# A change to a kernel

A Trainium2 kernel in raw Bass. Each change is traced through the code before it is run; then its result is given, and at the end why.

## The inputs

From the reference program:

~~~python
kernel_name = 'mk_vit_tower_cls_d2_tok_img768_r4_c0331a'
~~~

The reference program's inputs, by name, type and shape:

~~~text
x: float32 [4, 3, 64, 64]
cls_tok: float32 [1, 1, 192]
L0_tok_W0: float32 [64, 48]
L0_tok_b0: float32 [64]
L0_tok_W1: float32 [64, 192]
L0_tok_b1: float32 [64]
L0_tok_W2: float32 [64, 768]
L0_tok_b2: float32 [64]
L0_tok_Wf: float32 [192, 192]
L0_tok_bf: float32 [192]
L0_tok_idx0: int32 [4096]
L0_tok_idx1: int32 [1024]
L0_tok_idx2: int32 [256]
L0_attn_sc_token: float32 [1, 196, 192]
L0_attn_W_qkv: float32 [192, 576]
L0_attn_W_proj: float32 [192, 192]
L0_attn_b_proj: float32 [192]
L0_ffn_phi: float32 [192, 32, 32]
L0_ffn_scale: float32 [1]
L0_ffn_w1: float32 [32, 192, 768]
L0_ffn_b1: float32 [32, 768]
L0_ffn_w2: float32 [32, 768, 192]
L0_ffn_b2: float32 [32, 192]
L1_attn_w_in: float32 [576, 192]
L1_attn_b_in: float32 [576]
L1_attn_w_sf: float32 [576, 3]
L1_attn_b_sf: float32 [576]
L1_attn_h: float32 [48, 512]
L1_attn_norm_w: float32 [192]
L1_attn_w_out: float32 [192, 192]
L1_attn_b_out: float32 [192]
L1_ffn_router_w: float32 [192, 8]
L1_ffn_wi: float32 [8, 192, 768]
L1_ffn_wo: float32 [8, 768, 192]
~~~

## The kernel

This version passes the check below. Parts that the changes do not touch are left out, as marked.

~~~python
from contextlib import ExitStack
import concourse.bass as bass
from concourse import mybir
STAGES = 5
P = 128
B = 4
D = 192
DC = 2
DK = D // DC
NP_ = 256
JT = NP_ // P
TAIL = B * JT
NT = TAIL + 1
L = NP_ + 1
QUAD = 32
LN_EPS = 1e-5
# ... lines 17 to 23 left out
def bc(ap, axis, n):
    v = ap.unsqueeze(axis)
    return v.broadcast_to([*v.shape[:axis], n, *v.shape[axis + 1:]])
class Core:
    def __init__(self, nc, ctx):
        self.nc, self.ctx = nc, ctx
        self.in_stage, self.stage_sems = False, []
        self.ps = ctx.enter_context(nc.psum_tensor("banks", [P, 8, 512], F32))
        self.ident = self.sb("ident", [P, P])
        self.h = self.sb("h", [P, NT, D])
        self.xn = self.sb("xn", [P, NT, D])
        self.xt = self.sb("xt", [DK, DC, NT * P])
        self.stats = self.sb("stats", [P, NT, 6])
        self.mv = self.sb("mv", [P, NT, 2])
        self.veps = self.sb("veps", [P, NT])
        self.half = self.sb("half", [P, NT])
        self.rs = self.sb("rs", [P, NT])
        self.ones = self.sb("ones", [P, P])
        self.s_half, self.s_ones = self.sem("half_ready"), self.sem("ones_ready")
        self.preload = []
        self.s_ident = self.sem("ident_loaded")
    def sb(self, name, shape, dt=F32, ctx=None):
        return (ctx or self.ctx).enter_context(self.nc.sbuf_tensor(name, shape, dt))
    def sem(self, name):
        s = self.nc.alloc_semaphore(name=name)
        if self.in_stage:
            self.stage_sems.append(s)
        return s
class Norm:
    def __init__(self, k, tag):
        self.k = k
        self.stats = k.sem(f"{tag}_norm_stats")
        self.moments = k.sem(f"{tag}_norm_moments")
        self.veps = k.sem(f"{tag}_norm_veps")
        self.rstd = k.sem(f"{tag}_norm_rstd")
        self.normed = k.sem(f"{tag}_norm_normed")
        self.turned = k.sem(f"{tag}_norm_turned")
        self.xt_ready = k.sem(f"{tag}_norm_xt_ready")
    def vector(self, dve):
        k = self.k
        for t in range(NT):
            dve.bn_stats(k.stats[:, t, :], k.h[:, t, :]).then_inc(self.stats, 1)
        for t in range(NT):
            dve.wait_ge(self.stats, t + 1)
            dve.bn_aggr(k.mv[:, t, :], k.stats[:, t, :]).then_inc(self.moments, 1)
        dve.wait_ge(self.moments, NT)
        dve.tensor_scalar(k.veps[:, :], k.mv[:, :, 1], LN_EPS, None, ALU.add).then_inc(self.veps, 1)
        dve.wait_ge(self.rstd, 1)
        for t in range(NT):
            dve.tensor_scalar(k.xn[:, t, :], k.h[:, t, :], k.mv[:, t, 0:1], k.rs[:, t:t + 1],
                              ALU.subtract, ALU.mult).then_inc(self.normed, 1)
    def gpsimd(self, pool):
        k = self.k
        pool.wait_ge(self.veps, 1)
        pool.tensor_tensor(k.rs[:, :], k.veps[:, :], k.half[:, :], ALU.pow).then_inc(self.rstd, 1)
    def tensor(self, pe, src_ready=None):
        k = self.k
        src_ready = src_ready or self.normed
        for t in range(NT):
            pe.wait_ge(src_ready, t + 1)
            for c in range(DC):
                at = (t % 2) * 2 * P + c * P
                mm = pe.transpose(k.ps[0:DK, t // 2, at:at + P], k.xn[:, t, c * DK:(c + 1) * DK],
                                  k.ident[:, :])
            mm.then_inc(self.turned, 1)
    def scalar(self, act):
        k = self.k
        for g in range((NT + 1) // 2):
            n = min(2, NT - 2 * g)
            act.wait_ge(self.turned, 2 * g + n)
            act.activation(
                k.xt[:, :, 2 * g * P:(2 * g + n) * P].rearrange("p c (t q) -> p t c q", t=n),
                k.ps[0:DK, g, 0:2 * n * P].rearrange("p (t c q) -> p t c q", t=n, c=DC),
                ACT.Copy).then_inc(self.xt_ready, 1)
NORM_BANKS = (NT + 1) // 2
# ... lines 99 to 102 left out
def stage_tok(k, a):
    nc, ps = k.nc, k.ps
    with ExitStack() as st:
        def sb(name, shape, dt=F32):
            return k.sb(name, shape, dt, st)
# ... lines 108 to 124 left out
        x2t = sb("x2t", [48, 2, B, P])
        y0t = sb("y0t", [E_TOK, B * NP_])
        y1t = sb("y1t", [E_TOK, B * 64])
# ... lines 128 to 133 stand in the diff
        cls_in = k.sem("tok_cls_loaded")
        got = [k.sem(f"tok_gathered{i}") for i in range(3)]
        got0 = [got[0], k.sem("tok_gathered0b")]
# ... lines 137 to 144 left out
        with nc.Block() as block:
            @block.sync
            def _(sp):
                sp.dma_start(idx2[:, :], a["idx2"]).then_inc(idx_in, 16)
# ... lines 149 to 154 stand in the diff
                sp.dma_start(tb[:, :], a["tb"]).then_inc(w_in, 16)
                sp.dma_start(wf[:, :, :], a["twf"]).then_inc(w_in, 16)
                sp.dma_start(up1[:, :], a["up1"]).then_inc(w_in, 16)
# ... lines 158 to 161 left out
                for b in range(B):
                    sp.dma_start(k.h[QUAD * b:QUAD * b + 1, TAIL, :], a["cls"]).then_inc(cls_in, 16)
                for dst, src, loaded in k.preload:
                    sp.dma_start(dst, src).then_inc(loaded, 16)
                sp.wait_ge(cls_in, 16 * B)
            @block.gpsimd
            def _(pool):
                pool.memset(k.h[:, TAIL, :], 0.0).then_inc(cls_zero, 1)
                pool.memset(k.half[:, :], -0.5).then_inc(k.s_half, 1)
                pool.memset(k.ones[:, :], 1.0).then_inc(k.s_ones, 1)
                pool.wait_ge(idx_in, 48)
                for j in range(2):
                    pool.indirect_dma_start(g2[:, j, :], None, a["x2"],
                                            bass.IndirectOffsetOnAxis(ap=idx2[:, j:j + 1], axis=0)
                                            ).then_inc(got[2], 16)
                for j in range(8):
# ... lines 178 to 183 stand in the diff
                                            ).then_inc(got0[j // G_TOK], 16)
# ... lines 185 to 190 stand in the diff
                        mm = pe.transpose(ps[0:48, j, b * P:(b + 1) * P],
                                          g2[:, j, b * 48:(b + 1) * 48], k.ident[:, :])
                    mm.then_inc(tr2, 1)
                pe.wait_ge(w_in, 16 * (7 + B))
                pe.wait_ge(xt2, 2)
                for g in range(G_TOK):
                    mm = pe.matmul(ps[0:E_TOK, 2, 0:64].rearrange("p (b t) -> p b t", b=B),
# ... lines 198 to 209 stand in the diff
                mm.then_inc(tr1, 1)
                pe.wait_ge(xt1, 1)
                for c in range(2):
                    mm = pe.matmul(ps[0:E_TOK, 2, 256:512].rearrange("p (b t) -> p b t", b=B),
# ... lines 214 to 219 stand in the diff
                mm.then_inc(zm1, 1)
                for i in range(2):
                    pe.wait_ge(by0, i + 1)
                    for b in range(B):
                        mm = pe.transpose(ps[0:48, i, b * P:(b + 1) * P],
                                          g0b[:, i, b, :], k.ident[:, :])
# ... lines 226 to 232 left out
                for t in range(TAIL):
                    b, j = t // JT, t % JT
                    out = ps[:, (3, 4, 6, 7)[b], j * D:(j + 1) * D]
                    pe.wait_ge(yr0[b // 2], 1)
                    pe.matmul(out, y0t[:, t * P:(t + 1) * P], wf[:, 0, :], start=True, stop=False)
                    pe.matmul(out, up1[:, j * P:(j + 1) * P], z1[:, b, :], start=False, stop=False)
                    pe.matmul(out, up2[:, j * P:(j + 1) * P], z2[:, b, :], start=False,
# ... lines 240 to 249 stand in the diff
                                   ps[0:16, 3 + i, 0:2 * D], ACT.Copy).then_inc(zr2, 1)
                act.wait_ge(zm1, 1)
                for i in range(2):
                    act.activation(z1[0:64, 2 * i:2 * i + 2, :].rearrange("p b d -> p (b d)"),
                                   ps[0:64, 6 + i, 0:2 * D], ACT.Copy).then_inc(zr1, 1)
                act.wait_ge(ym0, 2)
                act.activation(y0t[:, 512:1024], ps[0:E_TOK, 5, :], ACT.Identity,
                               bias=tb[:, 0:1]).then_inc(yr0[1], 1)
            @block.vector
            def _(dve):
                dve.wait_ge(ym2, 1)
                dve.tensor_scalar(y2t[:, :], ps[0:E_TOK, 2, 0:64], tb[:, 2:3], None,
                                  ALU.add).then_inc(yr2, 1)
# ... lines 263 to 269 left out
                dve.tensor_scalar(y1t[:, :], ps[0:E_TOK, 2, 256:512], tb[:, 1:2], None,
                                  ALU.add).then_inc(yr1, 1)
# ... lines 272 to 282 left out
                dve.tensor_scalar(y0t[:, 0:512], ps[0:E_TOK, 2, :], tb[:, 0:1], None,
                                  ALU.add).then_inc(yr0[0], 1)
                for b in range(B):
# ... lines 286 to 291 stand in the diff
        @block.sync
        def _(sp):
            for b in range(B):
                sp.dma_start(out[b, 1:L, :].rearrange("(j p) d -> p j d", p=P),
                             k.h[:, JT * b:JT * (b + 1), :]).then_inc(stored, 16)
                sp.dma_start(out[b, 0:1, :], k.h[QUAD * b:QUAD * b + 1, TAIL, :]).then_inc(stored, 16)
            sp.wait_ge(stored, 16 * 2 * B)
HEADS = 12
DH = D // HEADS
# ... lines 301 to 304 left out
VW = QUAD
K_TILES = ((0, P), (P, P), (2 * P, 99), (2 * P + 98, 99))
# ... lines 307 to 309 left out
def alloc_attn(k, a, st):
# ... lines 311 to 314 left out
    k.head_mask = k.sb("head_mask", [P, HC, QUAD], F32, st)
# ... lines 316 to 320 left out
    k.preload += [(dst, a[n], k.s_attn_w) for dst, n in (
# ... lines 322 to 326 left out
def stage_attn(k, a):
    nc, ps = k.nc, k.ps
    with ExitStack() as st:
        def sb(name, shape, dt=F32):
            return k.sb(name, shape, dt, st)
# ... lines 332 to 349 left out
        norm = Norm(k, "attn")
# ... lines 351 to 358 left out
        scored_t, exped, cls_in, pv = (k.sem(f"attn_{n}") for n in ("scores_t", "exp", "cls_columns", "pv"))
# ... lines 360 to 364 left out
        with nc.Block() as block:
            @block.gpsimd
            def _(pool):
# ... lines 368 to 377 left out
                for n in range(CHUNKS):
                    b, c = n // HC, n % HC
                    for i in range(4):
# ... lines 381 to 386 left out
                        at = QUAD * b + 4 * c + g
# ... lines 388 to 396 left out
            def _(pe):
# ... lines 398 to 447 left out
                def scores(n, i):
# ... lines 449 to 451 left out
                    for q in range(2):
                        g = i % 2 * 2 + q
                        row = slice(QUAD * g, QUAD * g + DH)
# ... lines 455 to 467 left out
                def scores_t(n, i):
# ... lines 469 to 473 left out
                    for u in range(2):
                        at, kr = K_TILES[i % 2 * 2 + u]
# ... lines 476 to 506 left out
                def spread(n):
                    pe.wait_ge(rwide_r, n + 1)
                    for j in range(JT):
                        mm = pe.matmul(ps[:, 7, NP_ + j * P:NP_ + (j + 1) * P], rwide[:, n % 2, j, :],
                                       k.ident[:, :], start=True, stop=True)
                    mm.then_inc(rinv_b, 1)
# ... lines 513 to 528 left out
                for t in range(4):
                    at, kr = K_TILES[t]
# ... lines 531 to 560 left out
            def _(act):
                act.wait_ge(k.s_attn_w, 16 * N_ATTN_W)
                act.wait_ge(v3_m, 1)
                for c in range(HC):
                    act.wait_ge(ksc_m, c + 1)
                    act.activation(kt[:, c, :, L:NK], bc(ps[:, 5 + c, 0:SC], 1, B), ACT.Identity,
                                   bias=k.one_row[:, 0:1]).then_inc(ksc_r, 1)
# ... lines 568 to 580 left out
                for b in range(B):
                    for c in range(HC):
                        act.wait_ge(q_m, b * HC + c + 1)
                        act.activation(qt[:, c, b, :], ps[:, c, 0:L], ACT.Copy,
                                       scale=DH ** -0.5).then_inc(q_r, 1)
# ... lines 586 to 597 left out
                for n in range(CHUNKS):
                    for i in range(4):
# ... lines 600 to 603 left out
                        at = 2 + s % 2 * 2
# ... lines 605 to 613 left out
            def _(dve):
# ... lines 615 to 630 left out
                def negmax(n, i):
# ... lines 632 to 635 left out
                    at = QUAD * 2 * p + DH
# ... lines 637 to 647 left out
                for n in range(CHUNKS + 1):
                    for i in range(4):
# ... lines 650 to 656 left out
                        if i == 2 and n >= 1:
                            m = n - 1
                            dve.wait_ge(rinv_b, m + 1)
                            dve.tensor_tensor(ot[:, m // HC % 2, m % HC, :], oc[:, m % 2, 0:NP_],
                                              ps[:, 7, NP_:2 * NP_], ALU.mult).then_inc(ot_r, 1)
                        if i == 3 and n >= 1 and n % HC == 0:
# ... lines 663 to 665 left out
                            dve.tensor_tensor(hh, hh, ps[:, 7, 0:JT * D].rearrange("p (j d) -> p j d", j=JT),
                                              ALU.add).then_inc(h_r, 1)
# ... lines 668 to 672 left out
                dve.tensor_tensor(otc[:, :, 0:P:QUAD], clso[:, :, :].rearrange("p b c -> p c b"),
                                  rcls[:, :].rearrange("p (b c) -> p c b", b=B), ALU.mult).then_inc(otc_r, 1)
                dve.wait_ge(proj_c, 1)
                dve.tensor_tensor(k.h[:, TAIL, :], k.h[:, TAIL, :], ps[:, 5, 0:D],
                                  ALU.add).then_inc(h_r, 1)
def layout_attn(i):
# ... lines 679 to 681 left out
    def quarters(w):
        o = np.zeros((D, HEADS, QUAD), w.dtype)
        o[:, :, :DH] = w.reshape(D, HEADS, DH)
        return rows(o.reshape(D, HC * P))
    w = i["L0_attn_W_qkv"]
    wp = np.zeros((HC, HG4, QUAD, D), np.float32)
    wp[:, :, :DH] = i["L0_attn_W_proj"].reshape(HC, HG4, DH, D)
    wp[0, 0, DH] = i["L0_attn_b_proj"]
    mask = np.zeros((P, HC, QUAD), np.float32)
    for h in range(HEADS):
        mask[QUAD * (h % 4):QUAD * (h % 4) + DH, h // 4, h] = 1
    row = np.arange(P)
    sums = (row[:, None] == row[None, :] // QUAD * QUAD + DH).astype(np.float32)
    return {
        "wq": quarters(w[:, 0:D]), "wk": quarters(w[:, D:2 * D]), "wv": rows(w[:, 2 * D:]),
# ... lines 697 to 699 left out
        "one_row": (row % QUAD == DH).astype(np.float32).reshape(P, 1),
    }
EX = 32
SL = 32
ES = EX * SL
HID = 768
HJ = HID // P
R = P // SL
# ... lines 708 to 724 stand in the diff
        slots = k.sb("slots", [DK, DC, EX, B * SL], F32, st)
        cwt = k.sb("combine_t", [P, EC, NT * P], F32, st)
        cst = k.sb("expert_share_t", [EX, NT * P], F32, st)
        soft_dispatch(k, a, slots, cwt, cst)
        soft_experts(k, a, slots, cwt, cst)
# ... lines 730 to 747 stand in the diff
        se = sb("se", [P, NT, EX])
        fs = sb("fs", [P, NT, EX])
# ... lines 750 to 814 stand in the diff
                    if n >= 1:
                        pe.wait_ge(cwt_r, 2 * n)
                    for e in range(EC):
# ... lines 818 to 882 stand in the diff
                    act.activation(cst[:, c * 512:c * 512 + w], ps[0:EX, c, 0:w],
# ... lines 884 to 926 stand in the diff
                    dve.scalar_tensor_tensor(fs[:, t, :], f0[:, t, :], 1.0, se[:, t, :], ALU.mult,
                                             ALU.mult, accum_out=z[:, t:t + 1]).then_inc(fs_r, 1)
# ... lines 929 to 945 stand in the diff
        hid = k.sb("hid", [P, 2, HJ, P], F32, st)
        eo = k.sb("eo", [P, B, EC, D], F32, st)
        l1, gelu, l2, eo_r, used, comb, comb_c, added = (
            k.sem(f"soft_{n}") for n in ("layer1", "gelu", "layer2", "eo_ready", "weights_used",
                                         "combined", "combined_cls", "h_added"))
        FREE = R * B
        with nc.Block() as block:
            @block.sync
            def _(sp):
                with sp.Fori(1, EC) as i:
# ... lines 956 to 960 left out
            def _(pe):
                def layer1(i, r):
                    pe.wait_ge(k.s_w[r], i * 32 + 32)
                    for j in range(HJ):
                        for d in range(DC):
                            rhs = slots[:, d, ds(i * R + r, 1), :].rearrange("p e n -> p (e n)")
# ... lines 967 to 988 left out
                pe.wait_ge(eo_r, FREE + EX * B)
                for t in range(TAIL):
                    out = ps[:, t // 2, (t % 2) * D:(t % 2 + 1) * D]
                    col = slice(t * P, (t + 1) * P)
                    for e in range(EC):
                        pe.matmul(out, cwt[:, e, col], eo[:, t // JT, e, :], start=e == 0, stop=False)
                    pe.matmul(out, cst[:, col], k.b2[:, :], start=False, stop=True).then_inc(comb, 1)
                for b in range(B):
                    at = TAIL * P + QUAD * b
# ... lines 998 to 1002 left out
            def _(act):
                with act.Fori(0, EC) as i:
                    for r in range(R):
                        for j in range(HJ):
                            if j % 3 == 0:
                                act.wait_ge(l1, (i * R + r) * 2 + j // 3 + 1)
                            ins = act.activation(
                                hid[:, r % 2, j, :],
                                ps[:, 2 * (r % 2) + j // 3, (j % 3) * P:(j % 3 + 1) * P], ACT.Gelu,
                                bias=k.b1[:, ds(i * R + r, 1), j])
# ... lines 1013 to 1015 left out
            def _(dve):
# ... lines 1017 to 1043 left out
CH = 4
UC = 6
HG = 8
NG = NH // HG
# ... lines 1048 to 1051 left out
GP_ = HG // 2
HROWS = 2 * NG
RMS_EPS = 1e-6
class Mixer:
    def __init__(self, k, st):
        def sb(name, shape):
            return k.sb(f"hy_{name}", shape, F32, st)
        self.x0d = k.nc.dram_tensor("x0_rows", (2, DK, B, L), F32, kind="Internal").ap()
        self.x1, self.v = (sb(n, [P, JT, NH * B * CH]) for n in ("x1", "v"))
        self.x1c, self.vc = (sb(n, [P, CH * B]) for n in ("x1_cls", "v_cls"))
        self.band = sb("band", [P, 2, HG, BANDW])
        self.xrep = sb("x0_spread", [P, 2, GP_, L])
        self.hrow = sb("row", [P, L])
        self.own = sb("own_pair", [P, NG, 2])
        self.sel = sb("sel", [P, GP_, P])
        self.band_in = [k.sem(f"hy_band_loaded{r}") for r in range(2)]
        self.xrep_in = [k.sem(f"hy_x0_loaded{r}") for r in range(2)]
        self.const_in = k.sem("hy_mix_consts_loaded")
    def load_band(self, sp, a, g):
        sp.dma_start(self.band[:, g % 2, :, :], a["hband"][g]).then_inc(self.band_in[g % 2], 16)
    def load_x0(self, sp, g):
        for u in range(GP_):
            row = 2 * CH * (g * GP_ + u)
# ... lines 1075 to 1082 left out
def hyena_inputs(k, a, x):
    nc, ps = k.nc, k.ps
    with ExitStack() as st:
        def sb(name, shape, dt=F32):
            return k.sb(name, shape, dt, st)
# ... lines 1088 to 1095 left out
        norm = Norm(k, "hy")
# ... lines 1097 to 1100 left out
        with nc.Block() as block:
            @block.sync
            def _(sp):
# ... lines 1104 to 1119 left out
            def _(pool):
# ... lines 1121 to 1123 left out
            def _(pe):
# ... lines 1125 to 1141 left out
                def turn(q):
                    pe.wait_ge(c2, q + 1)
                    if q >= 3:
                        pe.wait_ge(xr, 2 * (q - 2))
                    for j in range(JT):
                        for b in range(B):
                            mm = pe.transpose(ps[:, 6 + j, b * DK:(b + 1) * DK],
                                              uc[:, q - 2, b, 1 + j * P:1 + (j + 1) * P],
                                              k.ident[0:DK, 0:DK])
                    mm.then_inc(tm, 1)
# ... lines 1152 to 1225 left out
    nc, ps = k.nc, k.ps
# ... lines 1227 to 1231 left out
        def sb(name, shape, dt=F32):
            return k.sb(name, shape, dt, st)
# ... lines 1234 to 1326 left out
                def squares(c):
                    pe.wait_ge(ysq_r, c + 1)
                    if c == 0:
                        pe.matmul(ps[:, MS, 0:NT], k.ident[:, :], zero[:, :], start=True, stop=False)
                    for t in range(JT):
                        pe.matmul(ps[:, MS, t * B:(t + 1) * B], ysq[:, c, 1 + t * P:1 + (t + 1) * P], image[:, :],
                                  start=False, stop=False)
                    pe.matmul(ps[:, MS, TAIL:NT], tail[:, :], ysq[:, c, 0:1], start=False,
                              stop=c == NG - 1).then_inc(ms_m, 1)
# ... lines 1336 to 1441 left out
    row = np.arange(P)
    spread = (lambda w: np.tile(w.reshape(NG, QUAD, -1).transpose(1, 0, 2), (B, 1, 1)))
# ... lines 1444 to 1470 left out
    nc, ps = k.nc, k.ps
    with ExitStack() as st:
        def sb(name, shape, dt=F32):
            return k.sb(name, shape, dt, st)
        rw = sb("router_w", [DK, DC, SE])
        tri = sb("before", [P, P])
# ... lines 1477 to 1508 left out
        norm = Norm(k, "switch")
# ... lines 1510 to 1517 left out
        xt_m, xt_r, h_m, h_a, h_v, ht_m, ht_a, ht_v, y_m, y_r, added = (
            k.sem(f"switch_{n}") for n in ("x_turned", "xt_ready", "layer1", "relu_left", "relu_right",
                                           "h_turned", "ht_left", "ht_right", "layer2", "y_ready", "added"))
# ... lines 1521 to 1585 left out
                def turn_x(i, r):
                    pe.wait_ge(xs_in[r], i * 16 + 16)
                    for d in range(DC):
                        mm = pe.transpose(ps[0:DK, 0, d * P:(d + 1) * P], xs[r][:, d * DK:(d + 1) * DK],
                                          k.ident[:, :])
                    mm.then_inc(xt_m, 1)
# ... lines 1592 to 1823 left out
~~~

## The check

Each version is built for the chip and then run in the instruction-level simulator with its race detector on. The run must end, and the outputs must be finite and agree with the reference within bounds. A version can fail by a data race, a semaphore race, a deadlock, NaN or inf, wrong values, a read of memory that it has not written, or a refusal by the build. The simulator fills memory that was never written with NaN and refuses most reads of bytes that still belong to an earlier tile.

## Change 1, to the kernel above

~~~diff
--- before.py
+++ after.py
@@ -128,6 +128,7 @@
         y2t = sb("y2t", [E_TOK, B * 16])
         z1 = sb("z1", [E_TOK + 1, B, D])
         z2 = sb("z2", [16, B, D])
+        phi = Phi(k, a, sb)
         idx_in = k.sem("tok_idx_loaded")
         w_in = k.sem("tok_weights_loaded")
         cls_zero = k.sem("tok_cls_rows_zero")
@@ -149,6 +150,7 @@
                 sp.dma_start(idx1[:, :], a["idx1"]).then_inc(idx_in, 16)
                 sp.dma_start(idx0[:, :], a["idx0"]).then_inc(idx_in, 16)
                 sp.dma_start(k.ident[:, :], a["ident"]).then_inc(k.s_ident, 16)
+                phi.load(sp)
                 sp.dma_start(w2[:, :, :], a["tw2"]).then_inc(w_in, 16)
                 sp.dma_start(w1[:, :, :], a["tw1"]).then_inc(w_in, 16)
                 sp.dma_start(w0[:, :], a["tw0"]).then_inc(w_in, 16)
@@ -178,6 +180,7 @@
                     pool.indirect_dma_start(g1[:, j, :], None, a["x1"],
                                             bass.IndirectOffsetOnAxis(ap=idx1[:, j:j + 1], axis=0)
                                             ).then_inc(got[1], 16)
+                phi.rnorms(pool)
                 for j in range(32):
                     pool.indirect_dma_start(g0[:, j // G_TOK, j % G_TOK, :], None, a["x0"],
                                             bass.IndirectOffsetOnAxis(ap=idx0[:, j:j + 1], axis=0)
@@ -185,6 +188,7 @@
             @block.tensor
             def _(pe):
                 pe.wait_ge(k.s_ident, 16)
+                phi.column_sums(pe, 5)
                 pe.wait_ge(got[2], 32)
                 for j in range(2):
                     for b in range(B):
@@ -198,12 +202,14 @@
                                    w2[:, g, :], x2t[:, g // 8, :, (g % 8) * 16:(g % 8 + 1) * 16],
                                    start=g == 0, stop=g == G_TOK - 1)
                 mm.then_inc(ym2, 1)
+                phi.spread(pe, 6)
                 pe.wait_ge(yr2, 1)
                 for b in range(B):
                     mm = pe.matmul(ps[0:16, 3 + b // 2, (b % 2) * D:(b % 2 + 1) * D],
                                    y2t[:, b * 16:(b + 1) * 16], wf[:, 2, :], start=True, stop=True)
                 mm.then_inc(zm2, 1)
                 pe.wait_ge(by1, 1)
+                pe.wait_ge(phi.ss_r, 1)
                 for b in range(B):
                     mm = pe.transpose(ps[0:96, 5, b * P:(b + 1) * P],
                                       g1b[:, b, :], k.ident[:, :])
@@ -214,6 +220,7 @@
                                    w1[:, c, :], x1t[:, :, c, :], start=c == 0, stop=c == 1)
                 mm.then_inc(ym1, 1)
                 pe.wait_ge(yr1, 1)
+                pe.wait_ge(phi.wide_r, 2)
                 for b in range(B):
                     mm = pe.matmul(ps[0:64, 6 + b // 2, (b % 2) * D:(b % 2 + 1) * D],
                                    y1t[:, b * 64:(b + 1) * 64], wf[:, 1, :], start=True, stop=True)
@@ -240,10 +247,14 @@
                               stop=True).then_inc(hm, 1)
             @block.scalar
             def _(act):
+                phi.squares(act)
+                phi.copy_sums(act, 5)
                 for i in range(2):
                     act.wait_ge(tr2, i + 1)
                     act.activation(x2t[:, i, :, :].rearrange("p b q -> p (b q)"), ps[0:48, i, :],
                                    ACT.Copy).then_inc(xt2, 1)
+                phi.diagonals(act)
+                phi.copy_factor(act, 6)
                 act.wait_ge(zm2, 1)
                 for i in range(2):
                     act.activation(z2[:, 2 * i:2 * i + 2, :].rearrange("p b d -> p (b d)"),
@@ -286,6 +297,7 @@
                     dve.wait_ge(hm, JT * (b + 1))
                     dve.tensor_copy(k.h[:, JT * b:JT * b + JT, :].rearrange("p t d -> p (t d)"),
                                     ps[:, (3, 4, 6, 7)[b], 0:JT * D]).then_inc(hr, 1)
+                phi.scale(dve)
 def store(k, out):
     stored = k.sem("out_stored")
     with k.nc.Block() as block:
@@ -708,17 +720,86 @@
 EC = EX // R
 L2_TINY = 1e-24
 def alloc_soft(k, a, st):
+    k.phi = k.sb("phi", [DK, DC, ES], F32, st)
     k.w1 = [k.sb(f"soft_w1_{r}", [DK, DC, HID], F32, st) for r in range(R)]
     k.w2 = [k.sb(f"soft_w2_{r}", [P, HJ, D], F32, st) for r in range(R)]
     k.b1 = k.sb("soft_b1", [P, EX, HJ], F32, st)
     k.b2 = k.sb("soft_b2", [EX, D], F32, st)
-    k.scale = k.sb("soft_scale", [DK, 1], F32, st)
+    k.scale = k.sb("soft_scale", [P, 1], F32, st)
+    k.s_phi = k.sem("soft_phi_loaded")
+    k.s_phi_unit = k.sem("soft_phi_unit")
     k.s_w = [k.sem(f"soft_w_loaded{r}") for r in range(R)]
     k.s_soft = k.sem("soft_small_loaded")
-    k.preload += [(k.b1[:, :, :], a["sb1"], k.s_soft), (k.b2[:, :], a["sb2"], k.s_soft),
-                  (k.scale[:, :], a["sscale"].broadcast_to([DK, 1]), k.s_soft)]
+    k.preload += [(k.b1[:, :, :], a["sb1"], k.s_soft), (k.b2[:, :], a["sb2"], k.s_soft)]
     for r in range(R):
         k.preload += [(k.w1[r][:, :, :], a["sw1"][r], k.s_w[r]), (k.w2[r][:, :, :], a["sw2"][r], k.s_w[r])]
+class Phi:
+    def __init__(self, k, a, sb):
+        self.k, self.a = k, a
+        self.sq = sb("phi_squares", [DK, DC, ES])
+        self.ss = sb("phi_ss", [P, EC])
+        self.ssm = sb("phi_ss_max", [P, EC])
+        self.rn = sb("phi_rnorm", [P, EC])
+        self.rs = sb("phi_rnorm_scaled", [P, EC])
+        self.diag = sb("phi_diag", [P, EC, P])
+        self.wide = sb("phi_factor", [DK, ES])
+        self.sq_r, self.ss_m, self.ss_r, self.ssm_r, self.rn_r, self.rs_r, self.diag_r, self.wide_m, self.wide_r = (
+            k.sem(f"phi_{n}") for n in ("squares", "ss", "ss_copied", "ss_max", "rnorm", "rnorm_scaled",
+                                        "diag", "spread", "factor"))
+    def load(self, sp):
+        k = self.k
+        sp.dma_start(k.phi[:, :, :], self.a["phi"]).then_inc(k.s_phi, 16)
+        sp.dma_start(k.scale[:, :], self.a["sscale"].broadcast_to([P, 1])).then_inc(k.s_phi, 16)
+    def squares(self, act):
+        act.wait_ge(self.k.s_phi, 32)
+        for d in range(DC):
+            act.activation(self.sq[:, d, :], self.k.phi[:, d, :], ACT.Square).then_inc(self.sq_r, 1)
+    def column_sums(self, pe, bank):
+        k = self.k
+        pe.wait_ge(k.s_ones, 1)
+        pe.wait_ge(self.sq_r, DC)
+        for e in range(EC):
+            for d in range(DC):
+                mm = pe.matmul(k.ps[:, bank, e:e + 1], self.sq[:, d, e * P:(e + 1) * P], k.ones[0:DK, 0:1],
+                               start=d == 0, stop=d == DC - 1)
+        mm.then_inc(self.ss_m, 1)
+    def copy_sums(self, act, bank):
+        act.wait_ge(self.ss_m, 1)
+        act.activation(self.ss[:, :], self.k.ps[:, bank, 0:EC], ACT.Copy).then_inc(self.ss_r, 1)
+    def rnorms(self, pool):
+        k = self.k
+        pool.wait_ge(self.ss_r, 1)
+        pool.tensor_scalar(self.ssm[:, :], self.ss[:, :], L2_TINY, None, ALU.max).then_inc(self.ssm_r, 1)
+        pool.wait_ge(self.ssm_r, 1)
+        pool.wait_ge(k.s_half, 1)
+        pool.tensor_tensor(self.rn[:, :], self.ssm[:, :], k.half[:, 0:EC], ALU.pow).then_inc(self.rn_r, 1)
+    def diagonals(self, act):
+        k = self.k
+        act.wait_ge(self.rn_r, 1)
+        act.activation(self.rs[:, :], self.rn[:, :], ACT.Copy, scale=k.scale[:, 0:1]).then_inc(self.rs_r, 1)
+        act.wait_ge(self.rs_r, 1)
+        act.wait_ge(k.s_ident, 16)
+        for e in range(EC):
+            act.activation(self.diag[:, e, :], k.ident[:, :], ACT.Copy, scale=self.rs[:, e:e + 1]
+                           ).then_inc(self.diag_r, 1)
+    def spread(self, pe, bank):
+        k = self.k
+        pe.wait_ge(self.diag_r, EC)
+        for c in range(2):
+            mm = pe.matmul(k.ps[0:DK, bank + c, :], k.ones[:, 0:DK],
+                           self.diag[:, 4 * c:4 * c + 4, :].rearrange("p e q -> p (e q)"), start=True, stop=True)
+        mm.then_inc(self.wide_m, 1)
+    def copy_factor(self, act, bank):
+        act.wait_ge(self.wide_m, 1)
+        for c in range(2):
+            act.activation(self.wide[:, c * 512:(c + 1) * 512], self.k.ps[0:DK, bank + c, :],
+                           ACT.Copy).then_inc(self.wide_r, 1)
+    def scale(self, dve):
+        dve.wait_ge(self.wide_r, 2)
+        dve.wait_ge(self.sq_r, DC)
+        for d in range(DC):
+            dve.tensor_tensor(self.k.phi[:, d, :], self.k.phi[:, d, :], self.wide[:, :],
+                              ALU.mult).then_inc(self.k.s_phi_unit, 1)
 def stage_soft(k, a):
     nc, ps = k.nc, k.ps
     with ExitStack() as st:
@@ -730,18 +811,19 @@
 def soft_dispatch(k, a, slots, cwt, cst):
     nc, ps = k.nc, k.ps
     ORDER = [TAIL, *range(TAIL)]
+    DWR = 4
+    EXR = 3
+    cls_rows = nc.dram_tensor("dispatch_cls", (B, ES), F32, kind="Internal").ap()
     with ExitStack() as st:
         def sb(name, shape, dt=F32):
             return k.sb(name, shape, dt, st)
-        phi = sb("phi", [DK, DC, ES])
-        ex = sb("ex", [P, 2, ES])
-        dw = sb("dw", [P, 3, ES])
-        dwc = sb("dwc", [P, ES])
+        ex = sb("ex", [P, EXR, ES])
+        dw = sb("dw", [P, DWR, ES])
+        dwb = sb("dwc_spread", [DK, B, ES])
         cw = sb("cw", [P, 2, ES])
-        half = sb("half_wide", [DK, ES])
-        ss = sb("ss", [P, NT])
-        ssm = sb("ssm", [P, NT])
-        rn = sb("rn", [P, NT])
+        dwc = cw[:, 1, :]
+        vmin = sb("variance_floor", [P, NT])
+        vd = sb("sum_of_squares", [P, NT])
         me = sb("me", [P, NT, EX])
         ngm = sb("ngm", [P, NT])
         f0 = sb("f0", [P, NT, EX])
@@ -750,65 +832,59 @@
         z = sb("z", [P, NT])
         zi = sb("zi", [P, NT])
         g = sb("g", [P, NT, EX])
-        f = sb("f", [P, NT, EX])
-        cs = sb("cs", [P, NT, EX])
-        sq = ex
-        pn = cw[0:DK, 0, :]
-        pr = cw[0:DK, 1, :]
-        norm = Norm(k, "soft")
-        phi_in = k.sem("soft_phi_loaded")
-        half_r, sq_r, colsum, pn_r, pr_r, ph1, phin = (
-            k.sem(f"soft_{n}") for n in ("half", "squares", "colsum", "phi_norms", "phi_rnorms",
-                                         "phi_unit", "phi_ready"))
-        ss_r, ssm_r, rn_r, xl_r = (k.sem(f"soft_{n}") for n in ("ss", "ssm", "rn", "unit"))
+        stats_r, moments, vmin_r, vd_r, rstd, normed, turned, xt_r = (
+            k.sem(f"soft_norm_{n}") for n in ("stats", "moments", "floor", "squares", "rstd", "normed",
+                                              "turned", "xt_ready"))
         logit, me_r, ngm_r, sub, exped, f0_r = (
             k.sem(f"soft_{n}") for n in ("logits", "expert_max", "max", "shifted", "exp", "max_factor"))
         se_r, fs_r, zi_r, f_r, cs_r, dw_r, cw_r, g_r = (
             k.sem(f"soft_{n}") for n in ("sums", "weighted_sums", "zinv", "f", "share", "dw", "cw", "g"))
-        cw_t, cwt_r, sl_m, sl_r, cs_t, cst_r = (
+        cw_t, cwt_r, sl_m, sl_r, cs_t, cst_r, dwc_out, dwb_in = (
             k.sem(f"soft_{n}") for n in ("cw_turned", "cwt_ready", "slots_product", "slots_ready",
-                                         "share_turned", "share_ready"))
+                                         "share_turned", "share_ready", "cls_stored", "cls_spread"))
+        def quarters(n):
+            return [] if n < 3 else [4 * ((n - 3) // 2) + 2 * ((n - 3) % 2) + q for q in range(2)]
         with nc.Block() as block:
             @block.sync
             def _(sp):
-                sp.dma_start(phi[:, :, :], a["phi"]).then_inc(phi_in, 16)
+                sp.wait_ge(dw_r, 1)
+                for b in range(B):
+                    sp.dma_start(cls_rows[b:b + 1, :], cw[QUAD * b:QUAD * b + 1, 1, :]).then_inc(dwc_out, 16)
+                sp.wait_ge(dwc_out, 16 * B)
+                sp.dma_start(dwb[:, :, :], bass.AP(tensor=cls_rows.tensor, offset=0,
+                                                   ap=[[0, DK], [ES, B], [1, ES]])).then_inc(dwb_in, 16)
+                sp.wait_ge(dwb_in, 16)
             @block.gpsimd
             def _(pool):
-                pool.memset(half[:, :], -0.5).then_inc(half_r, 1)
-                norm.gpsimd(pool)
-                pool.wait_ge(half_r, 1)
-                pool.wait_ge(pn_r, 1)
-                pool.tensor_tensor(pr, pn, half[:, :], ALU.pow).then_inc(pr_r, 1)
-                pool.wait_ge(ssm_r, 1)
-                pool.tensor_tensor(rn[:, :], ssm[:, :], k.half[:, :], ALU.pow).then_inc(rn_r, 1)
+                pool.wait_ge(vd_r, 1)
+                pool.tensor_tensor(k.rs[:, :], vd[:, :], k.half[:, :], ALU.pow).then_inc(rstd, 1)
                 for n, t in enumerate(ORDER):
                     pool.wait_ge(f_r, n + 1)
-                    if n == 0:
-                        pool.wait_ge(phin, DC)
+                    if n == 1:
+                        pool.wait_ge(dwc_out, 16 * B)
                     if n >= 2:
                         pool.wait_ge(cw_t, n - 1)
                     pool.tensor_tensor(cw[:, n % 2, :].rearrange("p (e s) -> p e s", e=EX),
-                                       ex[:, n % 2, :].rearrange("p (e s) -> p e s", e=EX),
-                                       bc(f[:, t, :], 2, SL), ALU.mult).then_inc(cw_r, 1)
+                                       ex[:, n % EXR, :].rearrange("p (e s) -> p e s", e=EX),
+                                       bc(f0[:, t, :], 2, SL), ALU.mult).then_inc(cw_r, 1)
             @block.tensor
             def _(pe):
-                pe.wait_ge(sq_r, 2)
-                for c in range(2):
-                    for d in range(DC):
-                        mm = pe.matmul(ps[0:DK, 5 + c, :], k.ones[0:DK, 0:DK],
-                                       sq[0:DK, d, c * 512:(c + 1) * 512], start=d == 0, stop=d == DC - 1)
-                mm.then_inc(colsum, 1)
-                norm.tensor(pe, xl_r)
-                pe.wait_ge(phin, DC)
-                pe.wait_ge(norm.xt_ready, NORM_BANKS)
+                def turn_x(n):
+                    t, bank = ORDER[n], (4 + n // 2 if n < 8 else 3)
+                    pe.wait_ge(normed, n + 1)
+                    for c in range(DC):
+                        at = (n % 2) * 2 * P + c * P
+                        mm = pe.transpose(ps[0:DK, bank, at:at + P], k.xn[:, t, c * DK:(c + 1) * DK], k.ident[:, :])
+                    mm.then_inc(turned, 1)
                 def logits(n):
                     t = ORDER[n]
+                    pe.wait_ge(xt_r, n + 1 if n != 1 else NT)
                     if n >= 2:
                         pe.wait_ge(sub, n - 1)
                     for c in range(2):
                         for d in range(DC):
                             mm = pe.matmul(ps[:, 2 * (n % 2) + c, :], k.xt[:, d, t * P:(t + 1) * P],
-                                           phi[:, d, c * 512:(c + 1) * 512], start=d == 0, stop=d == DC - 1)
+                                           k.phi[:, d, c * 512:(c + 1) * 512], start=d == 0, stop=d == DC - 1)
                     mm.then_inc(logit, 1)
                 def turn(n):
                     pe.wait_ge(cw_r, n + 1)
@@ -818,65 +894,77 @@
                         mm = pe.transpose(ps[:, 4 + e // 4, (e % 4) * P:(e % 4 + 1) * P],
                                           cw[:, n % 2, e * P:(e + 1) * P], k.ident[:, :])
                     mm.then_inc(cw_t, 1)
-                def slot_inputs(b):
+                def slot_inputs(m):
+                    b, d, c = m // 4, m % 4 // 2, m % 2
                     pe.wait_ge(dw_r, 2 * b + 3)
-                    for q in range(4):
-                        d, c = q // 2, q % 2
-                        m = 4 * b + q
-                        if m >= 2:
-                            pe.wait_ge(sl_r, m - 1)
-                        out = ps[0:DK, 6 + m % 2, :]
-                        dim, col = slice(d * DK, (d + 1) * DK), slice(c * 512, (c + 1) * 512)
-                        for j in range(JT):
-                            pe.matmul(out, k.xn[:, 2 * b + j, dim], dw[:, (2 * b + j) % 3, col],
-                                      start=j == 0, stop=False)
-                        row = slice(QUAD * b, QUAD * b + 1)
-                        pe.matmul(out, k.xn[row, TAIL, dim], dwc[row, col], start=False,
-                                  stop=True).then_inc(sl_m, 1)
+                    if m >= 2:
+                        pe.wait_ge(sl_r, m - 1)
+                    for j in range(JT):
+                        mm = pe.matmul(ps[0:DK, 6 + m % 2, :], k.xn[:, 2 * b + j, d * DK:(d + 1) * DK],
+                                       dw[:, (2 * b + j) % DWR, c * 512:(c + 1) * 512], start=j == 0, stop=j == JT - 1)
+                    mm.then_inc(sl_m, 1)
+                pe.wait_ge(k.s_phi_unit, DC)
+                for _ in range(4):
+                    pe.matmul(ps[:, 2, :], k.ident[0:DK, :], k.phi[:, 0, 0:512], start=True, stop=True)
+                for n in range(4):
+                    turn_x(n)
                 logits(0)
+                for n in range(4, NT):
+                    turn_x(n)
                 logits(1)
                 for n in range(NT):
-                    turn(n)
                     if n + 2 < NT:
                         logits(n + 2)
-                    if n >= 2 and n % 2 == 0:
-                        slot_inputs(n // 2 - 1)
+                    if n >= 1:
+                        turn(n - 1)
+                    for m in quarters(n):
+                        slot_inputs(m)
+                for m in quarters(NT):
+                    slot_inputs(m)
+                turn(NT - 1)
+                for m in quarters(NT + 1):
+                    slot_inputs(m)
                 pe.wait_ge(cs_r, NT)
                 for t in range(NT):
-                    mm = pe.transpose(ps[0:EX, t // 4, (t % 4) * P:(t % 4 + 1) * P], cs[:, t, :],
+                    mm = pe.transpose(ps[0:EX, t // 4, (t % 4) * P:(t % 4 + 1) * P], fs[:, t, :],
                                       k.ident[:, :])
                 mm.then_inc(cs_t, 1)
             @block.scalar
             def _(act):
-                act.wait_ge(phi_in, 16)
-                for d in range(DC):
-                    act.activation(sq[0:DK, d, :], phi[:, d, :], ACT.Square).then_inc(sq_r, 1)
-                for t in range(NT):
-                    act.wait_ge(norm.normed, t + 1)
-                    act.activation(dw[:, 0, 0:D], k.xn[:, t, :], ACT.Square,
-                                   accum_out=ss[:, t:t + 1]).then_inc(ss_r, 1)
-                    act.wait_ge(ss_r, t + 1)
-                norm.scalar(act)
-                for n in range(NT):
+                def copy_xt(n):
+                    t, bank, at = ORDER[n], (4 + n // 2 if n < 8 else 3), n % 2 * 2 * P
+                    act.wait_ge(turned, n + 1)
+                    act.activation(k.xt[:, :, t * P:(t + 1) * P],
+                                   ps[0:DK, bank, at:at + 2 * P].rearrange("p (c q) -> p c q", c=DC),
+                                   ACT.Copy).then_inc(xt_r, 1)
+                def exps(n):
                     t = ORDER[n]
                     act.wait_ge(sub, n + 1)
-                    act.activation(ex[:, n % 2, :], ex[:, n % 2, :], ACT.Exp).then_inc(exped, 1)
+                    act.activation(ex[:, n % EXR, :], ex[:, n % EXR, :], ACT.Exp).then_inc(exped, 1)
                     act.wait_ge(ngm_r, n + 1)
-                    act.activation(f0[:, t, :], me[:, t, :], ACT.Exp,
-                                   bias=ngm[:, t:t + 1]).then_inc(f0_r, 1)
+                    act.activation(f0[:, t, :], me[:, t, :], ACT.Exp, bias=ngm[:, t:t + 1]).then_inc(f0_r, 1)
+                def factors(n):
+                    t = ORDER[n]
+                    act.wait_ge(zi_r, n + 1)
+                    act.activation(f0[:, t, :], f0[:, t, :], ACT.Copy, scale=zi[:, t:t + 1]).then_inc(f_r, 1)
+                    act.activation(fs[:, t, :], fs[:, t, :], ACT.Copy, scale=zi[:, t:t + 1]).then_inc(cs_r, 1)
+                def copy_cwt(n):
+                    t = ORDER[n]
                     act.wait_ge(cw_t, n + 1)
                     for c in range(2):
                         act.activation(cwt[:, 4 * c:4 * c + 4, t * P:(t + 1) * P],
                                        ps[:, 4 + c, :].rearrange("p (e q) -> p e q", e=4),
                                        ACT.Copy).then_inc(cwt_r, 1)
-                    if n >= 2 and n % 2 == 0:
-                        b = n // 2 - 1
-                        for q in range(4):
-                            d, c = q // 2, q % 2
-                            act.wait_ge(sl_m, 4 * b + q + 1)
-                            act.activation(slots[:, d, c * 16:(c + 1) * 16, b * SL:(b + 1) * SL],
-                                           ps[0:DK, 6 + (4 * b + q) % 2, :].rearrange(
-                                               "p (e s) -> p e s", e=16), ACT.Copy).then_inc(sl_r, 1)
+                for n in range(NT):
+                    copy_xt(n)
+                exps(0)
+                for n in range(NT):
+                    if n + 1 < NT:
+                        exps(n + 1)
+                    factors(n)
+                    if n >= 1:
+                        copy_cwt(n - 1)
+                copy_cwt(NT - 1)
                 act.wait_ge(cs_t, 1)
                 for c in range(3):
                     w = min(512, NT * P - c * 512)
@@ -884,43 +972,37 @@
                                    ACT.Copy).then_inc(cst_r, 1)
             @block.vector
             def _(dve):
-                dve.wait_ge(colsum, 1)
-                dve.tensor_scalar(pn, ps[0:DK, 5:7, :].rearrange("p c n -> p (c n)"), L2_TINY, None,
-                                  ALU.max).then_inc(pn_r, 1)
-                dve.wait_ge(phi_in, 16)
-                dve.wait_ge(k.s_soft, 48)
-                norm.vector(dve)
-                dve.wait_ge(ss_r, NT)
-                dve.tensor_scalar(ssm[:, :], ss[:, :], L2_TINY, None, ALU.max).then_inc(ssm_r, 1)
-                dve.wait_ge(pr_r, 1)
-                for d in range(DC):
-                    dve.scalar_tensor_tensor(phi[:, d, :], phi[:, d, :], k.scale[:, 0:1], pr,
-                                             ALU.mult, ALU.mult).then_inc(phin, 1)
-                dve.wait_ge(rn_r, 1)
-                for t in range(NT):
-                    dve.tensor_scalar(k.xn[:, t, :], k.xn[:, t, :], rn[:, t:t + 1], None,
-                                      ALU.mult).then_inc(xl_r, 1)
+                for n, t in enumerate(ORDER):
+                    dve.bn_stats(k.stats[:, t, :], k.h[:, t, :]).then_inc(stats_r, 1)
+                for n, t in enumerate(ORDER):
+                    dve.wait_ge(stats_r, n + 1)
+                    dve.bn_aggr(k.mv[:, t, :], k.stats[:, t, :]).then_inc(moments, 1)
+                dve.wait_ge(moments, NT)
+                dve.tensor_scalar(vmin[:, :], k.mv[:, :, 1], L2_TINY, L2_TINY * LN_EPS, ALU.mult,
+                                  ALU.add).then_inc(vmin_r, 1)
+                dve.wait_ge(vmin_r, 1)
+                dve.scalar_tensor_tensor(vd[:, :], k.mv[:, :, 1], float(D), vmin[:, :], ALU.mult,
+                                         ALU.max).then_inc(vd_r, 1)
+                dve.wait_ge(rstd, 1)
+                for t in ORDER:
+                    dve.tensor_scalar(k.xn[:, t, :], k.h[:, t, :], k.mv[:, t, 0:1], k.rs[:, t:t + 1],
+                                      ALU.subtract, ALU.mult).then_inc(normed, 1)
                 def shift(n):
                     t = ORDER[n]
                     dve.wait_ge(logit, n + 1)
                     x = ps[:, 2 * (n % 2):2 * (n % 2) + 2, :].rearrange("p c (e s) -> p (c e) s", s=SL)
                     dve.tensor_reduce(me[:, t, :], x, AXX, ALU.max).then_inc(me_r, 1)
                     dve.wait_ge(me_r, n + 1)
-                    if n >= 2:
-                        dve.wait_ge(cw_r, n - 1)
-                    else:
-                        dve.wait_ge(colsum, 1)
-                    dve.tensor_tensor(ex[:, n % 2, :].rearrange("p (e s) -> p e s", e=EX), x,
+                    if n >= EXR:
+                        dve.wait_ge(cw_r, n - EXR + 1)
+                    dve.tensor_tensor(ex[:, n % EXR, :].rearrange("p (e s) -> p e s", e=EX), x,
                                       bc(me[:, t, :], 2, SL), ALU.subtract).then_inc(sub, 1)
                     dve.tensor_reduce(ngm[:, t:t + 1], me[:, t, :], AXX, ALU.max,
                                       negate=True).then_inc(ngm_r, 1)
-                shift(0)
-                for n in range(NT):
+                def weights(n):
                     t = ORDER[n]
-                    if n + 1 < NT:
-                        shift(n + 1)
                     dve.wait_ge(exped, n + 1)
-                    e3 = ex[:, n % 2, :].rearrange("p (e s) -> p e s", e=EX)
+                    e3 = ex[:, n % EXR, :].rearrange("p (e s) -> p e s", e=EX)
                     dve.tensor_reduce(se[:, t, :], e3, AXX, ALU.add).then_inc(se_r, 1)
                     dve.wait_ge(se_r, n + 1)
                     dve.wait_ge(f0_r, n + 1)
@@ -929,17 +1011,32 @@
                     dve.reciprocal(g[:, t, :], se[:, t, :]).then_inc(g_r, 1)
                     dve.wait_ge(fs_r, n + 1)
                     dve.reciprocal(zi[:, t:t + 1], z[:, t:t + 1]).then_inc(zi_r, 1)
-                    dve.wait_ge(zi_r, n + 1)
-                    dve.tensor_scalar(f[:, t, :], f0[:, t, :], zi[:, t:t + 1], None,
-                                      ALU.mult).then_inc(f_r, 1)
-                    dve.tensor_scalar(cs[:, t, :], fs[:, t, :], zi[:, t:t + 1], None,
-                                      ALU.mult).then_inc(cs_r, 1)
                     dve.wait_ge(g_r, n + 1)
-                    if n >= 4:
-                        dve.wait_ge(sl_m, 4 * ((t - 3) // 2) + 4)
-                    dst = dwc[:, :] if t == TAIL else dw[:, t % 3, :]
+                    if n >= 1 + DWR:
+                        dve.wait_ge(sl_m, 4 * ((t - DWR) // 2) + 4)
+                    dst = dwc if t == TAIL else dw[:, t % DWR, :]
                     dve.tensor_tensor(dst.rearrange("p (e s) -> p e s", e=EX), e3,
                                       bc(g[:, t, :], 2, SL), ALU.mult).then_inc(dw_r, 1)
+                def copy_slots(m):
+                    b, d, c = m // 4, m % 4 // 2, m % 2
+                    dve.wait_ge(sl_m, m + 1)
+                    dve.wait_ge(dwb_in, 16)
+                    dve.wait_ge(xt_r, NT)
+                    at = TAIL * P + QUAD * b
+                    dve.scalar_tensor_tensor(
+                        slots[:, d, c * 16:(c + 1) * 16, b * SL:(b + 1) * SL],
+                        dwb[:, b, c * 512:(c + 1) * 512].rearrange("p (e s) -> p e s", e=16),
+                        k.xt[:, d, at:at + 1],
+                        ps[0:DK, 6 + m % 2, :].rearrange("p (e s) -> p e s", e=16),
+                        ALU.mult, ALU.add).then_inc(sl_r, 1)
+                shift(0)
+                for n in range(NT + 2):
+                    if n + 1 < NT:
+                        shift(n + 1)
+                    if n < NT:
+                        weights(n)
+                    for m in quarters(n):
+                        copy_slots(m)
 def soft_experts(k, a, slots, cwt, cst):
     nc, ps = k.nc, k.ps
     with ExitStack() as st:
~~~

### Trace

1. The hunks in order.
- `stage_tok` builds `Phi`; SP calls `phi.load` (`k.phi`, `k.scale`, `s_phi`).
- Pool calls `phi.rnorms` between the `g1` and `g0` gathers.
- PE: `column_sums` (bank 5), `spread` (banks 6, 7), waits on `ss_r` 1 and `wide_r` 2.
- ACT: `squares`, `copy_sums`, `diagonals`, `copy_factor`. DVE: `phi.scale` last.
- `alloc_soft`: `k.phi` [96,2,1024], `k.scale` [128,1], `s_phi`, `s_phi_unit`; the scale leaves `s_soft`.
- Class `Phi`: seven buffers, nine semaphores.
- `soft_dispatch`: rings `ex` 3, `dw` 4; `dwc` aliases `cw[:, 1, :]`; new `dwb`, `cls_rows`, `vmin`, `vd`; `f`, `cs`, `Norm` removed; `quarters`.
- SP block: `cw` rows to DRAM and back. Pool block: `k.rs`, then `cw` from `f0`.
- PE block: `turn_x` (banks 4-7, 3), `logits`, `turn`, `slot_inputs(m)`, four dummy matmuls into bank 2.
- ACT block: `copy_xt`, `exps`, `factors`, `copy_cwt`. DVE block: norm, `shift`, `weights`, `copy_slots`.

2. Phi banks in `stage_tok`. EC = 32 // 4 = 8. `column_sums` runs e = 0..7 into columns 0..7 of bank 5, each group closed before the next `start`. The Trainium skill, page "PSUM — Partial Sum Buffer", states that a first matmul clears bits, not data, so finished columns survive. Can the `g1b` transposes overwrite bank 5 before the copy? `pe.wait_ge(phi.ss_r, 1)` precedes them. Banks 6, 7: `spread` writes, `copy_factor` reads after `wide_m`, and the `y1t` matmuls follow `pe.wait_ge(phi.wide_r, 2)`.

3. A cycle in `stage_tok`? `squares` needs `s_phi` 32 (two DMAs, full count). `column_sums` needs `s_ones` (Pool, early) and `sq_r` 2. `rnorms` needs `ss_r`. `diagonals` follows the `xt2` copies on ACT, which need `tr2`, issued before `spread`. `spread` needs `diag_r` 8, and `zm2` comes after it on PE while ACT waits for `zm2` after `copy_factor`. The chain is linear. `scale` overwrites `k.phi` after `sq_r` 2, which covers the `squares` reads. `diagonals` waits `rs_r` before using `rs` as a scale.

4. Values. `wide[d, e*128+q]` = sum over p of `diag[p, e, q]` = `rs[q, e]`, the factor for column e*128+q, matching `sq[:, d, e*P:(e+1)*P]`. The unit vector of a layer-normed row is (h − mean)/sqrt(D·var), which `vd` = max(192·var, tiny) with power −0.5 gives. `k.half[:, 0:8]` lies inside [128, 9]. The class-row term is `dwb * xt + psum`, with `k.xt[:, d, 1024 + 32b]` the class token of image b. The arithmetic holds.

5. `turn_x` and `copy_xt` run by hand. Bank = 4 + n // 2 for n < 8, else 3; half = n % 2.
- n = 0: bank 4, columns 0:256. n = 1: bank 4, columns 256:512.
- n = 2, 3: bank 5, both halves. n = 4, 5: bank 6. n = 6, 7: bank 7. n = 8: bank 3.
PE issues `for n in range(4): turn_x(n)`, and the only wait inside is `pe.wait_ge(normed, n + 1)`. ACT's `copy_xt(0)` waits `act.wait_ge(turned, n + 1)`, so 1, and reads `ps[0:96, 4, 0:256]`. Meanwhile `turn_x(1)` waits for `normed` 2 only and writes `ps[0:96, 4, 256:512]`. Does any line hold `turn_x(1)` until `xt_r` 1, or `copy_xt(0)` until `turned` 2? The first PE wait on `xt_r` is in `logits(0)`, after `turn_x(3)`. The removed `Norm.scalar` waited `turned` 2g + n and read a whole bank after both transposes; that wait went with it. Both accesses cover partitions 0-95 of bank 4, quadrants 0-2. The same PSUM page states that a TensorE write and a ScalarE read on one bank and quadrant collide even at disjoint columns. The pair is unordered, and repeats at n = (2,3), (4,5), (6,7).

6. Other bank reuse in the PE block. `turn_x(8)` writes bank 3; `logits(1)` writes banks 2, 3 after `xt_r` NT = 9, so all copies are done. The dummy matmuls write bank 2 with no reader before `logits(1)`; matmuls complete in program order. `turn(0)` (banks 4, 5) and `slot_inputs(0)` (bank 6) come after `logits(1)`, hence after `xt_r` 9. `turn(n)` waits `cwt_r` 2n. The last transposes into banks 0-2 wait `cs_r` 9, downstream of `shift(8)` through `zi_r`. These close.

7. The `cw[:, 1, :]` alias. `weights(0)` (t = TAIL = 8) writes `dwc`, raising `dw_r` to 1. SP reads rows 0, 32, 64, 96 after that and counts `dwc_out` to 64. Pool's first write of slot 1 is n = 1, behind `pool.wait_ge(dwc_out, 16 * B)`. The reload waits for 64 too, and `copy_slots` waits `dwb_in` 16. No gap here.

8. Ring `ex`, 3 slots. `shift(3)` rewrites slot 0 after `cw_r` 1. The DVE reads of slot 0 in `weights(0)`: the `se` reduce is waited by `se_r`; the `dw` multiply raises `dw_r`, which DVE never waits on. At n = 3, DVE's order is shift(1), weights(0), shift(2), weights(1), shift(3): later in-queue ops are waited between them. For `shift(3)`, `logit` 4 needs `sub` 2 only, so the order rests on the FIFO queue plus those intervening waits.

9. Ring `dw`, 4 slots, t = n − 1. `weights(5)`: t = 4, slot 0, waits `sl_m` 4. `quarters(3)` = [0,1], `quarters(4)` = [2,3], (9) = [12,13], (10) = [14,15]. `slot_inputs(2)` needs `sl_r` 1 from `copy_slots(0)`, issued at DVE trip 3, before `weights(5)`. `weights(8)`: t = 7, waits 8, given at trip 6. `slot_inputs(12)` needs `dw_r` 9, the final count. `weights(5)` needs `exped` 6, `logits(5)` at PE trip 3, which precedes `slot_inputs(0)`. No cycle appears.

10. In-place `factors`. `f0` and `fs` are rewritten after `zi_r` n + 1; the reciprocal waited `fs_r` n + 1, so DVE's read of `f0` and write of `fs` are done. Pool reads `f0` after `f_r`. On ACT, `exps(n+1)` needs `sub` n + 2, needing `cw_r` n − 1, from `factors(n−2)`: earlier.

11. Remaining points. The removed `dve.wait_ge(k.s_soft, 48)` fitted three preloads, and `s_soft` has two now; no wait on `s_soft` is printed in `soft_experts`. `copy_slots` has one PSUM tensor input, and its SBUF operands start at partition 0. SBUF grows by 8 KiB (`phi`) plus about 16 KiB in `stage_tok`; `dwb` adds 16 KiB; the total cannot be formed from the printed lines.

12. Weighing. Steps 2-4 and 6-10 close. Step 5 does not: no semaphore orders the ScalarE read of bank 4, columns 0:256, against the TensorE write of bank 4, columns 256:512, on any schedule, and four banks repeat the pattern. The bytes are disjoint, so a report depends on the conflict being judged by bank and on overlap, but PE runs `turn_x(1)` right as `turned` reaches 1. The forecast is a PSUM bank conflict at the start of `soft_dispatch`.

Verdict before the run: it fails with a data race (chance of passing: 22 in 100).

### Result

The version failed with a data race.

~~~text
PsumBankConflict: PSUM bank conflict (core 0): Activation READ(banks) and the earlier PE WRITE(banks) both use PSUM bank 4, partitions 0-31, and nothing orders them: the earlier instruction is PE instruction #792 and engine Activation is only synchronized with PE instructions through #790.
Prior Instruction I-2247 :  PE Matmult out=[dt.float32@banks_set+2432:[[4096, 96], [1, 128]]] in=[dt.float32@ident_set:[[128, 128], [1, 128]], dt.float32@xn_set+96:[[1728, 128], [1, 96]]] start_tensor_calc=True stop_tensor_calc=True is_transpose=True tile_size=(128, 128) tile_position=(0, 0)  update:S[soft_norm_turned]++1
Current Instruction I-2485 : ACT Activation wait:S[soft_norm_turned]>=1 out=[dt.float32@xt_set+1024:[[2304, 96], [1152, 2], [1, 128]]] in=[dt.float32@banks_set+2048:[[4096, 96], [1, 256]], 0, 1, 0] func=ActivationFunctionType.Copy  update:S[soft_norm_xt_ready]++1
~~~

## Trying a fix

Step 5 found this fault. PE #792 is the second transpose of `turn_x(1)`, writing from column 384 of bank 4; `copy_xt(0)`, waiting `soft_norm_turned` 1, is ordered only through #790. The wait must count both tiles of the bank, and tile 8 alone in bank 3.

~~~diff
--- before.py
+++ after.py
@@ -934,5 +934,5 @@
                 def copy_xt(n):
                     t, bank, at = ORDER[n], (4 + n // 2 if n < 8 else 3), n % 2 * 2 * P
-                    act.wait_ge(turned, n + 1)
+                    act.wait_ge(turned, min(n // 2 * 2 + 2, NT))
                     act.activation(k.xt[:, :, t * P:(t + 1) * P],
                                    ps[0:DK, bank, at:at + 2 * P].rearrange("p (c q) -> p c q", c=DC),
~~~

The waits become 2, 2, 4, 4, 6, 6, 8, 8, 9, so each bank's transposes precede both its copies. No cycle arises: `turn_x(1)` to `turn_x(3)` precede `logits(0)`, and the later `turn_x` calls wait only for `normed`. No space is added. The main risk is a hidden fault: the removed wait on `s_soft` may have covered `b1` and `b2` in `soft_experts`, whose waits are not printed. Chance of passing: 77 in 100.

The patched version passed the check.

The run confirms the wait: the bank conflict is gone and no other fault was reported; the patched version was not run on a chip. It cures the fault and gives up only the overlap of an even position's copy with its partner's transposes. "tile 8 alone in bank 3" is a position: `ORDER[8]` is tile 7, and tile 8 comes first, in bank 4. The forecast's remark on `b1` and `b2` guessed at left-out lines; the run reported no fault there.

## Why change 1 failed

The deciding rule comes from the Trainium skill, page "PSUM — Partial Sum Buffer": a TensorE write and a ScalarE read must be ordered per bank and quadrant, not per address. Before the change, `Norm.scalar` kept it by waiting `2 * g + n`, which counted both tiles of a bank.

A chip can be harmed when the two accesses overlap: that page reports status 1004 and wrong reads even at disjoint columns (not run for this kernel).

The trace in hindsight. The forecast was right, and step 5 decided it. The message settles the doubt in step 12: the conflict is judged by bank and partitions and by missing order, whatever the columns; the report does not depend on overlap in time, as step 12 said. The repeats in banks 5, 6 and 7 were not reported; the patched version orders them too. The `ex` reuse of step 8 stands unchanged in the patched version, so the simulator accepts it; on a chip it is not run. Step 11 left open the `b1`, `b2` wait and the SBUF total; the passing run reported no fault in either.

To carry over. When a change makes a PSUM copy wait per tile instead of per bank, list which tiles share each bank and check that no TensorE write to the other columns, on the same quadrants, can be in flight during that read. Each such write must be ordered before the copy or after it, or the tiles need separate banks or quadrants.
